# A change to a kernel

A Trainium2 kernel in raw Bass. Each change is traced through the code before it is run; then its result is given, and at the end why.

## The inputs

The reference program's inputs, by name, type and shape:

~~~text
x: float32 [256, 1024]
src: int32 [8192]
dst: int32 [8192]
L0_gnn_W_hh: float32 [2048, 1024]
L0_gnn_b_hh: float32 [1024]
L0_gnn_W_oo: float32 [2048, 1024]
L0_gnn_b_oo: float32 [1024]
L0_gnn_W_ho: float32 [2048, 1024]
L0_gnn_b_ho: float32 [1024]
L0_gnn_W_a: float32 [1024, 1]
L0_gnn_b_a: float32 [1]
L0_gnn_W_hn: float32 [2048, 1024]
L0_gnn_b_hn: float32 [1024]
L0_gnn_W_on: float32 [2048, 1024]
L0_gnn_b_on: float32 [1024]
L0_ffn_hasher_w: float32 [32, 1024]
L0_ffn_keys: float32 [256, 32]
L0_ffn_values_down: float32 [256, 1024, 32]
L0_ffn_values_up: float32 [256, 32, 1024]
L0_ffn_scale: float32 [1]
~~~

## The kernel

This version passes the check below. Parts that the changes do not touch are left out, as marked.

~~~python
from contextlib import ExitStack
import concourse.bass as bass
from concourse import mybir
from concourse.alu_op_type import AluOpType as ALU
F32 = mybir.dt.float32
F32R = mybir.dt.float32r
BF16 = mybir.dt.bfloat16
F16 = mybir.dt.float16
I32 = mybir.dt.int32
U32 = mybir.dt.uint32
ACT = mybir.ActivationFunctionType
RMAX = bass.bass_isa.ReduceOp.max
P = 128
N = 256
NT = N // P
# ... lines 16 to 26 left out
NBK = 16
WN = JT + NBK
MOST = WN - 1
COLS = HEAD + WN
IN_NF = 32
IN_RAW = 16
CHUNK = 4
REGS = 8
EARLY = 3
ROW_SETS = 4
COL_SETS = 6
ROW = 80
CHUNKS = (JT + CHUNK - 1) // CHUNK
STACK_BASE = (0, 64, 128, 192)
STACK_HI = (0, 64, 0, 64)
STACK_BLOCK = (0, 1, 2, 3)
PART = 16
ACT_WINDOWS = 48
PEN = 4
PIECES = 4
POOL_TURN = {28 + n: 14 + 2 * n for n in range(2 * PIECES)}
XP = 256
PD = 32
TOPK = 4
GX = 16
UNIT = 4096
WUNITS = 20
SLOT_W = WUNITS // 2
XT = XP // 2
PER = 12
TWINS = PER // 2
FIXED = GX // 2
HOTS = 3
HOT = HOTS * PER
FIRST_COLD = GX + HOT
COLD = (XP - FIRST_COLD) // PER
PAIRS = (COLD + 1) // 2
SLOTS = 64
# ... lines 65 to 71 stand in the diff
BLOCKS = GX * PD // P
def gnn_ffn(nc, x, src, dst, W_hh, b_hh, W_oo, b_oo, W_ho, b_ho, W_a, b_a, W_hn, b_hn, W_on, b_on,
            hasher_w, keys, values_down, values_up, scale, out):
    ctx = ExitStack()
    with ctx:
        def sb(name, shape, dt=F32, where=ctx):
            return where.enter_context(nc.sbuf_tensor(name, shape, dt))
        def sem(name):
            return ctx.enter_context(nc.semaphore(name))
        with ExitStack() as beneath:
            below_first = sb("below_first", [P, SMALL], F32, beneath)
            sum_hi = sb("sum_hi", [P, D], F32R, beneath)[:]
            below_second = sb("below_second", [P, SMALL], F32, beneath)
            sum_lo = sb("sum_lo", [P, D], F32R, beneath)[:]
        raw = sb("raw", [P, 2, UNIT])
        whi = sb("whi", [P, 2, UNIT], F32R)
        wlo = sb("wlo", [P, 2, UNIT], F32R)
        with ExitStack() as beneath:
            ring = sb("ring", [P, 2, 4, P], F32R, beneath)
        with ExitStack() as beneath:
            keep = sb("keep", [P, 5, JT], F32, beneath)
        xt = sb("xt", [P, NT, D])
        wa_b = xt[:, 1, :]
        with ExitStack() as beneath:
            put = sb("put", [P, 2, N], F32R, beneath)
            packed_odd = sb("packed_odd", [P, 2 * BLK * 3 * SLOTS], F32R, beneath)
        nf = sb("nf", [P, NT, D])
        nT = sb("nT", [P, C, TURNED_OWN], F32R)
        iota = sb("iota", [P, N])
        iota16 = sb("iota16", [P, N], F16)
        small = sb("small", [P, 48])
        node, block_pos, rel_neg, spare, row_no, scale_b, ba_b = (
            small[:, a:b] for a, b in ((0, 2), (2, 6), (6, 7), (7, 8), (8, 9), (9, 10), (10, 11)))
        sel_ones = small[0:5, 11:12]
        ident = sb("ident", [P, P])
        ident16 = sb("ident16", [P, P], F16)
        ones16 = sb("ones16", [P, P], F16)
        below16 = sb("below16", [P, P], F16)
        stats = sb("stats", [P, NT, 2, 6])
        mv = sb("mv", [P, NT, 2])
# ... lines 112 to 131 stand in the diff
        bias_hi = sb("bias_hi", [5, D], F32R)
        bias_lo = sb("bias_lo", [5, D], F32R)
        segmax = sb("segmax", [P, N])
        segall = sb("segall", [P, N])
        logit = sb("logit", [P, COLS])
        peak = sb("peak", [P, COLS])
        ex = sb("ex", [P, COLS])
        ex_16 = sb("ex_16", [P, COLS], F16)
        ex_lo = sb("ex_lo", [P, COLS])
        idx_col = sb("idx_col", [P, 2, ET])
        slot_idx = sb("slot_idx", [P, 2, WN])
        slot_idx16 = sb("slot_idx16", [P, 2, WN], F16)
        bucket_first = sb("bucket_first", [P, NBK])
        with ExitStack() as first:
            ohx = sb("ohx", [P, 2, 8, P], F32R, first)
            idx_b = sb("idx_b", [P, 2, HEAD * P], I32, first)
            chunk_row = sb("chunk_row", [P, ROW_SETS, CHUNK, P], F16, first)
        with ExitStack() as routing:
            sim = sb("sim", [P, NT, XP], F32, routing)
# ... lines 151 to 164 stand in the diff
        with ExitStack() as early:
            idx_rows = sb("idx_rows", [ET, 2, P], I32, early)
            idx_rowf = sb("idx_rowf", [ET, 2, P], F32, early)
            bias = sb("bias", [5, D], F32, early)
        with ExitStack() as edge:
            tab_src = sb("tab_src", [P, 4, D], F32R, edge)
            with ExitStack() as sorting:
                block2 = sb("block2", [P, 2, JT], F32, sorting)
                bucket = sb("bucket", [P, JT], F32, sorting)
                in_bucket = sb("in_bucket", [P, NBK, JT], F16, sorting)
                count16 = sb("count16", [JT, NBK], F16, sorting)
                earlier = sb("earlier", [JT, NBK, JT], F16, sorting)
                total = sb("total", [P, NBK], F32, sorting)
                total_i = sb("total_i", [P, NBK], I32, sorting)
                windows = sb("windows", [P, 3, NBK], F32, sorting)
                place = sb("place", [P, NBK, JT], F32, sorting)
                slot = sb("slot", [P, JT], F32, sorting)
                slot_i = sb("slot_i", [P, 3, JT], I32, sorting)
            tab_dst = sb("tab_dst", [P, 4, D], F32R, edge)
            with ExitStack() as looped:
                node_tail = sb("node_tail", [P, WN - IN_NF - IN_RAW, P], BF16, looped)
            chunk_gap = sb("chunk_gap", [P, CHUNK, WN], F16, edge)
            part_idx = sb("part_idx", [P, 2, WN], F16, edge)
            head_gap = sb("head_gap", [P, 4, P], F16, edge)
        fold = nf[:, 0, :]
        chunk_col = nf[:].rearrange("p t n -> p (t n)").bitcast(F16)[:, 0:COL_SETS * CHUNK * 2 * WN]\
            .rearrange("p (s j n) -> p s j n", s=COL_SETS, j=CHUNK)
        node_first = nf[:].rearrange("p t n -> p (t n)").bitcast(BF16).rearrange("p (w e) -> p w e", e=P)
        node_last = raw[:, 1, 0:D].bitcast(BF16).rearrange("p (w e) -> p w e", e=P)
        def node_hot(w, count=1):
            kept, at = ((node_first, w) if w < IN_NF else (node_tail, w - IN_NF) if w < WN - IN_RAW
                        else (node_last, w - (WN - IN_RAW)))
            some = kept[:, at:at + count, :]
            return some[:, 0, :] if count == 1 else some
        pen_head = segall
        gap = segall[:].bitcast(F16)
        ex_hi = logit
        win_block = (ex, ex_lo)
# ... lines 203 to 206 left out
        feat_hi = tab_dst[:, 0:2, :].rearrange("p a (c e) -> p (a c) e", e=P)
        feat_lo = tab_dst[:, 2:4, :].rearrange("p a (c e) -> p (a c) e", e=P)
        nf_hi, nf_lo = (wlo[:, 1, NT * D * k:NT * D * (k + 1)].rearrange("p (t n) -> p t n", t=NT) for k in range(2))
        seg_top = bucket_first[0:NH, 0:4]
        seg_part = bucket_first[0:NH, 4:8].bitcast(BF16)[:, 0:4]
        seg_rest = bucket_first[0:NH, 8:12]
        seg_rows = bucket_first[:, 12:16].bitcast(BF16).rearrange("p (b k) -> p b k", k=2)
        ones = sb("ones", [P, P])
        hash_w = sb("hash_w", [PD, D])
        hash2 = sb("hash2", [P, C, 2 * PD], F32R)
        keys_n = sb("keys_n", [P, NT, 2 * PD])
        keysT = sb("keysT", [2 * PD, XP])
        with ExitStack() as late:
            pT = sb("pT", [P, NT, N], F32, late)
            rden = sb("rden", [P, N], F32, late)
            with ExitStack() as pairs:
                head_src = sb("head_src", [P, HEAD, N], F16, pairs)
                head_dst = sb("head_dst", [P, HEAD, 4, 2, NH], F16, pairs)
                oh_dst = sb("oh_dst", [P, WN, 2, NH], F16, pairs)
            junk2 = oh_dst[:, 0:8, :, :].bitcast(BF16).rearrange("p (s k) a n -> p s (k a n)", s=4)
            spread_out = oh_dst[:].rearrange("p w a n -> p (w a n)").bitcast(F32)
            block_peak = spread_out[:, 512:512 + 8 * ROW].rearrange("p (w b) -> p w b", b=8)
            in_block = spread_out[:, 1152:1152 + 4 * ROW].rearrange("p (w b) -> p w b", b=4)
            seg_diag = spread_out[0:NH, 1472:1472 + N].rearrange("p (b n) -> p b n", b=4)
            zT = sb("zT", [P, C, TURNED], F32R, late)
        hT_sb = sb("hT_sb", [2 * PD, N])
        with ExitStack() as static:
            gT_first_hi = sb("gT_first_hi", [P, BLOCKS, N], F32R, static)
            gT_first_lo = sb("gT_first_lo", [P, BLOCKS, N], F32R, static)
            chosen16 = sb("chosen16", [P, NT, TOPK, XT], F16, static)
        cold_even = sb("cold_even", [P, C * 4 * 2 * SLOTS], F32R)
        raw_third = sb("raw_third", [P, SMALL])
        top = sb("top", [P, NT, 8])
        topi = sb("topi", [P, NT, 8], U32)
        topf = sb("topf", [P, NT, 8])
        tope = sb("tope", [P, NT, 8])
        tsum = sb("tsum", [P, NT, 2])
        by_rank = sb("by_rank", [1, XT - FIXED], I32)
        cold_route = sb("cold_route", [P, PAIRS, PER])
        cold_x = [part.rearrange("p (c j a s) -> p c j a s", c=C, j=4, a=2)
                  for part in (cold_even[:], nT[:].rearrange("p c n -> p (c n)")[:, 0:C * 4 * 2 * SLOTS])]
        packed = [g[:].rearrange("p (a b q s) -> p a b q s", a=2, b=BLK, q=3) for g in (packed_even, packed_odd)]
        last_hi, last_lo = (cold_even[:, k * D:(k + 1) * D] for k in range(2))
        before_silu, other_half = act_g[:, 1, 0:PERW], gw[:, 1, 0:PERW]
        rows_hi2, rows_lo2 = ([w[:, t, SMALL:UNIT].rearrange("p (c q) -> p c q", c=C) for t in range(NT)]
                              for w in (whi, wlo))
        ps = ctx.enter_context(nc.psum_tensor("ps", [P, 8 * HALF], F32))
        def bank(b, n=1):
            return ps[:, b * HALF:(b + n) * HALF]
        def pairs_hl(b):
            return bank(4 + b)[0:NH, :].rearrange("p (k a n) -> p k a n", k=4, a=2)
        turned_cn = [[bank(b, 2).rearrange("p (c n) -> p c n", c=C) for b in both] for both in ((0, 2), (6, 2))]
        high_cn = bank(4, 4).rearrange("p (c n) -> p c n", c=C)
        x_loaded = [sem(f"x_loaded{t}") for t in range(NT)]
        idx_loaded = sem("idx_loaded")
        small_loaded = sem("small_loaded")
        edge_loaded = sem("edge_loaded")
        first_batch = sem("first_batch")
        batch_loaded = sem("batch_loaded")
        loaded = [sem(f"loaded{s}") for s in range(2)]
        loaded_late = [sem(f"loaded_late{s}") for s in range(2)]
        hi_ready = [sem(f"hi_ready{s}") for s in range(2)]
        lo_ready = [sem(f"lo_ready{s}") for s in range(2)]
        used = [sem(f"used{s}") for s in range(2)]
        consts = sem("consts")
        pool_chain = sem("pool_chain")
        chain = sem("chain")
        var_ready = sem("var_ready")
        root_ready = sem("root_ready")
        norm_ready = sem("norm_ready")
        nfhi_ready = sem("nfhi_ready")
        nflo_ready = sem("nflo_ready")
        turned = sem("turned")
        turned_hi = sem("turned_hi")
        turned_lo = sem("turned_lo")
        both_ready = sem("both_ready")
        picker_ready = sem("picker_ready")
        feat_done = sem("feat_done")
        feathi_ready = sem("feathi_ready")
        featlo_ready = sem("featlo_ready")
        idx_float = sem("idx_float")
        bucket_ready = sem("bucket_ready")
# ... lines 289 to 371 left out
        taken_ready = sem("taken_ready")
# ... lines 373 to 377 left out
        rowslo_ready = sem("rowslo_ready")
        put_turned = sem("put_turned")
        put_ready = sem("put_ready")
        xhi_moved = sem("xhi_moved")
        xhi_ready = sem("xhi_ready")
        xlo_moved = sem("xlo_moved")
        xlo_ready = sem("xlo_ready")
        lo_across = sem("lo_across")
        down_added = sem("down_added")
        sumhi_ready = sem("sumhi_ready")
        sumlo_ready = sem("sumlo_ready")
        raw_loaded = [sem(f"raw_loaded{q}") for q in range(RAWS)]
        silu_ready = sem("silu_ready")
        gw_ready = sem("gw_ready")
        gT_done = sem("gT_done")
        gThi_ready = sem("gThi_ready")
        gTlo_ready = sem("gTlo_ready")
        summed = sem("summed")
        x3_ready = sem("x3_ready")
        out_ready = sem("out_ready")
        stored = sem("stored")
        def pair_of(i):
            return (2, 0, 1, 2, 0, 2)[i]
        def rows(w, half, quarter):
            v = w[half * D:(half + 1) * D, :].rearrange("(c p) n -> p c n", c=C)
            return v[:, 4 * quarter:4 * quarter + 4, :]
        unit_source = [rows(w, h, q) for w in (W_hh, W_oo, W_ho) for h in range(2) for q in range(2)]
        unit_source += [rows(w, h, q) for h in range(2) for w in (W_hn, W_on) for q in range(2)]
        down_v = values_down.rearrange("n (p c) w -> p n (c w)", c=C)
        up_v = values_up.rearrange("n w d -> (n w) d").rearrange("(b q) d -> q b d", q=P)
        down_twins = values_down.rearrange("(m k) (p c) w -> p m k (c w)", k=2, c=C)
        up_twins = values_up.rearrange("(m k) w d -> (k w) m d", k=2)
        raw_down = raw[:, 0, :].rearrange("p (n k) -> p n k", n=GX)
        raw_up = raw[:, 1, :].rearrange("p (b d) -> p b d", b=BLOCKS)
        def half(t, s, j, down=False):
            flat = t[:, s, j * UNIT // 2:(j + 1) * UNIT // 2]
            if not down:
                return flat
# ... lines 416 to 422 stand in the diff
        for u in range(2, HOTS):
            units += [("hot down", u), ("hot up", u - 1)]
        units.append(("hot up", HOTS - 1))
        for i in range(PAIRS):
            units += [("down", 2 * i + a) for a in sides(i)]
            units += [("up", 2 * i - 2 + a) for a in sides(i - 1) if i]
        units += [("up", 2 * PAIRS - 2 + a) for a in sides(PAIRS - 1)]
        unit_no = {unit: n for n, unit in enumerate(units)}
        down_units = {n for n, (kind, _) in enumerate(units) if kind in ("hot down", "down")}
        def hot_down_unit(u):
            return unit_no["hot down", u]
        def hot_up_unit(u):
            return unit_no["hot up", u]
        def down_unit(i, a):
            return unit_no["down", 2 * i + a]
        def up_unit(i, a):
            return unit_no["up", 2 * i + a]
        def turn_of(n):
            return SLOT_W + 1 + n // 2
        def ring_half(t, n, j):
            if t is raw:
                flat = raw_ring[n % RAWS]
                if n in down_units:
                    return flat.rearrange("p (n c w) -> p c n w", n=PER, c=C)[:, 4 * j:4 * j + 4, :, :]
                return flat.rearrange("p (b h n) -> p b h n", b=BLK, h=2)[:, :, j, :]
            flat = t[:, n % 2, j * SMALL // 2:(j + 1) * SMALL // 2]
            return flat.rearrange("p (c n w) -> p c n w", c=4, n=PER) if n in down_units else\
                flat.rearrange("p (b n) -> p b n", b=BLK)
        def up_bank(i):
            return 4 if i == PAIRS - 1 else 6
        def sums_of(i):
            return (last_hi, last_lo) if i == PAIRS - 1 else (sum_hi, sum_lo)
        def cold_tiles(b):
            return min(4, COLD - 4 * b)
        def rows_hi(aT, c, t):
            return aT[:, c, NH:NH + P] if t == 0 else aT[:, c, N:N + P]
        def rows_lo(aT, c, t):
            if t:
# ... lines 461 to 471 left out
        @block.sync
        def _(sp):
            x_v = x.rearrange("(t p) n -> p t n", p=P)
            for t in range(NT):
                sp.dma_start(xt[:, t, :], x_v[:, t, :]).then_inc(x_loaded[t], 16)
            for u in range(WUNITS):
                s, n = u % 2, u // 2
                if u == 15:
                    sp.wait_ge(blocks_peaked, 1)
                if u == 16:
                    for t in range(NT):
                        sp.dma_start(xt[:, t, :], x_v[:, t, :]).then_inc(x_again, 16)
                    sp.dma_start(hash_w[:], hasher_w).then_inc(hash_loaded, 16)
                    for a in range(2):
                        sp.dma_start(keys_n[:, :, a * PD:(a + 1) * PD], keys.rearrange("(t p) w -> p t w", p=P))\
                            .then_inc(hash_loaded, 16)
                if u == 0:
                    sp.wait_ge(x_loaded[0], 16)
                for j, there in enumerate((loaded, loaded_late)):
                    if n:
                        sp.wait_ge(lo_ready[s], 2 * n - 1 + j)
                    two = raw[:, s, :].rearrange("p (c n) -> p c n", c=4)[:, 2 * j:2 * j + 2, :]
                    sp.dma_start(two, unit_source[u][:, 2 * j:2 * j + 2, :]).then_inc(there[s], 16)
                if u == 1:
                    for q, b in enumerate((b_hh, b_oo, b_ho, b_hn, b_on)):
                        sp.dma_start(bias[q:q + 1, :], b.rearrange("(a n) -> a n", a=1)).then_inc(small_loaded, 16)
                    sp.dma_start(scale_b[:], scale.partition_broadcast(P)).then_inc(small_loaded, 16)
                    sp.dma_start(ba_b[:], b_a.partition_broadcast(P)).then_inc(edge_loaded, 16)
                    sp.wait_ge(norm_ready, NT)
                    sp.dma_start(wa_b, W_a.rearrange("n a -> (n a)").partition_broadcast(P)).then_inc(edge_loaded, 16)
            sp.wait_ge(lo_ready[0], 2 * SLOT_W)
            sp.dma_start(raw_down, down_v[:, 0:GX, :]).then_inc(loaded[0], 16)
            sp.wait_ge(lo_ready[1], 2 * SLOT_W)
            sp.dma_start(raw_up, up_v[:, 0:BLOCKS, :]).then_inc(loaded[1], 16)
            sp.wait_ge(list_ready, 1)
            for n, (kind, k) in enumerate(units):
                first = TWINS * k + (HOTS * TWINS if kind in ("down", "up") else 0)
# ... lines 509 to 516 stand in the diff
                up = raw_ring[n % RAWS].rearrange("p (b d) -> p b d", b=BLK)
                for q, twin in enumerate(twins):
                    if n in down_units:
                        to, of = down[:, q:q + 1, :, :], down_twins[:, bass.ds(twin, 1), :, :]
                    else:
                        to, of = up[q % 2:P:2, q // 2:q // 2 + 1, :], up_twins[:, bass.ds(twin, 1), :]
                    sp.dma_start(to, of).then_inc(raw_loaded[n % RAWS], 16)
            out_v = out.rearrange("(t p) n -> p t n", p=P)
            for n in range(2 * NT):
                t, cols = n % 2, slice((n // 2) * HALF, (n // 2 + 1) * HALF)
                sp.wait_ge(out_ready, n + 1)
                sp.dma_start(out_v[:, t, cols], xt[:, t, cols]).then_inc(stored, 16)
            sp.wait_ge(stored, 16 * 2 * NT)
        @block.gpsimd
        def _(pool):
            made = [0]
            def constant(ins):
                made[0] += 1
                ins.then_inc(consts, 1)
                pool.wait_ge(consts, made[0])
            nc.gpsimd.memset(ident[:], 0.0).then_inc(pool_chain, 1)
            nc.gpsimd.memset(sel_ones[:], 1.0).then_inc(pool_chain, 1)
            pool.wait_ge(pool_chain, 2)
            constant(nc.gpsimd.affine_select(out=ident[:], in_=ident[:], compare_op=ALU.not_equal, fill=1.0,
                                             base=0, pattern=[[-1, P]], channel_multiplier=1))
            for col, part, base in ((0, 0, NH), (0, NH, 0), (1, 0, P), (1, NH, P + NH)):
                constant(nc.gpsimd.iota(node[part:part + NH, col:col + 1], pattern=[[0, 1]], base=base,
                                        channel_multiplier=1, allow_small_or_imprecise_dtypes=True))
            constant(nc.gpsimd.iota(row_no[:], pattern=[[0, 1]], base=0, channel_multiplier=1,
                                    allow_small_or_imprecise_dtypes=True))
            constant(nc.gpsimd.affine_select(out=sel[:], in_=sel_ones[:].unsqueeze(2).to_broadcast([5, 5, P]),
                                             compare_op=ALU.is_equal, fill=0.0, base=0, pattern=[[-1, 5], [0, P]],
                                             channel_multiplier=1))
            constant(nc.gpsimd.iota(iota[:], pattern=[[1, N]], base=0, channel_multiplier=0,
                                    allow_small_or_imprecise_dtypes=True))
            constant(nc.gpsimd.tensor_copy(iota16[:], iota[:]))
            constant(nc.gpsimd.memset(segmax[:], NEVER))
            for b in range(4):
# ... lines 555 to 594 left out
            for w in range(WN):
# ... lines 596 to 603 left out
                if w in POOL_TURN:
# ... lines 605 to 608 left out
                    last = nc.gpsimd.tensor_tensor(half(wlo, 1, j)[:, cols], half(raw, 1, j)[:, cols],
                                                   half(whi, 1, j)[:, cols].bitcast(F32), ALU.subtract)
                    if q == PIECES - 1:
                        last.then_inc(lo_ready[1], 1)
# ... lines 613 to 621 left out
            nc.gpsimd.tensor_tensor(half(wlo, 0, 0), half(raw, 0, 0), half(whi, 0, 0).bitcast(F32), ALU.subtract)\
                .then_inc(lo_ready[0], 1)
# ... lines 624 to 630 left out
            for j in range(2):
                pool.wait_ge(hi_ready[0], 2 * SLOT_W + (j + 1))
                nc.gpsimd.tensor_tensor(half(wlo, 0, j, True), half(raw, 0, j, True),
                                        half(whi, 0, j, True).bitcast(F32), ALU.subtract).then_inc(lo_ready[0], 1)
            constant(nc.gpsimd.iota(twin_no[:], pattern=[[0, 1]], base=0, channel_multiplier=1,
                                    allow_small_or_imprecise_dtypes=True))
            nc.gpsimd.tensor_scalar(tie_row[:, 0:FIXED], iota[:, 0:FIXED], -4096.0, 65536.0, ALU.mult, ALU.add)\
                .then_inc(consts, 1)
            nc.gpsimd.tensor_scalar(tie_row[:, FIXED:XT], iota[:, FIXED:XT], -1.0 / XT, float(XT - 1) / XT, ALU.mult,
                                    ALU.add).then_inc(consts, 1)
            def choose(pair):
                for j in (2 * pair + a for a in sides(pair)):
                    for t in range(NT):
                        last = nc.gpsimd.tensor_scalar(pick[:, t, j, :], iota16[:, 1:SLOTS + 1], taken[:, t, j:j + 1], None,
# ... lines 645 to 663 left out
            for i in range(2):
                for part in range(2):
                    last = nc.gpsimd.tensor_scalar(packed[i][:, part, :, 1, :],
                                                   iota[:, 0:SLOTS].unsqueeze(1).to_broadcast([P, BLK, SLOTS]),
# ... lines 668 to 670 left out
        def _(act):
# ... lines 672 to 682 left out
            def hi(s, n, first=False, down=False, parts=(0, 1)):
                for j in parts:
                    act.wait_ge(loaded_late[s] if j and n < SLOT_W else loaded[s], 16 * n + 16)
                    if not first:
                        act.wait_ge(used[s], 2 * n + (j - 1))
                    nc.scalar.activation(half(whi, s, j, down), half(raw, s, j, down), ACT.Copy)\
# ... lines 689 to 790 left out
            def window_columns(i):
# ... lines 792 to 803 left out
                if 2 * i == WN - IN_RAW:
                    act.wait_ge(lo_ready[1], 14)
# ... lines 806 to 850 left out
            hi(0, SLOT_W, down=True)
# ... lines 852 to 854 left out
            hi(1, SLOT_W, parts=(0,))
            turn_hi(1, 1)
            hi(1, SLOT_W, parts=(1,))
# ... lines 858 to 860 left out
            for t in range(NT):
                nc.scalar.activation(tope[:, t, 0:TOPK], tope[:, t, TOPK:2 * TOPK], ACT.Exp,
                                     accum_out=tsum[:, t, 0:1]).then_inc(tope_ready, 1)
            act.wait_ge(used[0], 2 * (SLOT_W + 1))
            nc.scalar.activation(act_g[:, 1, :], bank(5), ACT.Silu).then_inc(silu_ready, 1)
            def ring_hi(n, parts=(0, 1)):
                for j in parts:
                    act.wait_ge(raw_loaded[n % RAWS], 16 * TWINS * (n // RAWS + 1))
                    act.wait_ge(used[n % 2], 2 * turn_of(n) + (j - 1))
                    nc.scalar.activation(ring_half(whi, n, j), ring_half(raw, n, j), ACT.Copy)\
                        .then_inc(hi_ready[n % 2], 1)
            def rows_part(t):
                act.wait_ge(used[t], 2 * (SLOT_W + 1))
                nc.scalar.activation(rows_hi2[t], nf[:, t, :].rearrange("p (q c) -> p c q", c=C), ACT.Copy)\
                    .then_inc(rowshi_ready, 1)
            def hot_silu(u):
                n = hot_down_unit(u)
                act.wait_ge(used[n % 2], 2 * turn_of(n) + 2)
                nc.scalar.activation(act_g[:, :, 0:PERW], bank(4, 2).rearrange("p (t n) -> p t n", t=NT)[:, :, 0:PERW],
                                     ACT.Silu).then_inc(silu_ready, 1)
            def send_across(i, a):
                n = down_unit(i, a)
                act.wait_ge(used[n % 2], 2 * turn_of(n) + 2)
                to, other = (slice(a * SLOTS, (a + 1) * SLOTS), slice((1 - a) * SLOTS, (2 - a) * SLOTS))
                nc.scalar.activation(other_half[to, :], bank(4 + a)[other, 0:PERW], ACT.Copy).then_inc(lo_across, 1)
            def cold_silu(i):
                rows = slice(0, len(sides(i)) * SLOTS)
                act.wait_ge(down_added, 2 * i + len(sides(i)))
                nc.scalar.activation(act_g[rows, 0, 0:PERW], before_silu[rows, :], ACT.Silu).then_inc(silu_ready, 1)
# ... lines 890 to 892 left out
            def cold_gT_hi(i):
                act.wait_ge(gT_done, 1 + HOTS + i + 1)
                some = slice(0, len(sides(i)))
                nc.scalar.activation(packed[i % 2][:, 0, :, 0:3:2, :][:, :, some, :],
                                     bank(4)[:, 0:PERW].rearrange("p (b t s) -> p b t s", b=BLK, t=2)[:, :, some, :],
# ... lines 898 to 904 left out
            def put_part(i):
# ... lines 906 to 908 left out
                rows = slice(0, len(sides(i)) * SLOTS)
# ... lines 910 to 923 left out
            gT_hi_part(1, gT_hi[:], bank(6, 2)[:, 0:2 * PERW])
# ... lines 925 to 928 left out
            gT_hi_part(2, gT_hi[:], bank(6, 2)[:, 0:2 * PERW])
# ... lines 930 to 934 left out
            gT_hi_part(3, gT_hi[:], bank(6, 2)[:, 0:2 * PERW])
# ... lines 936 to 980 left out
        def _(dve):
# ... lines 982 to 986 left out
            def lo(s, n, down=False, parts=(0, 1)):
                for j in parts:
                    dve.wait_ge(hi_ready[s], 2 * n + (j + 1))
                    nc.vector.tensor_tensor(half(wlo, s, j, down), half(raw, s, j, down),
                                            half(whi, s, j, down).bitcast(F32), ALU.subtract)\
                        .then_inc(lo_ready[s], 1)
# ... lines 993 to 1293 left out
            dve.wait_ge(lo_ready[0], 15)
# ... lines 1295 to 1331 left out
            for t in range(NT):
                if t == 0:
                    dve.wait_ge(folded, 2)
                else:
                    dve.wait_ge(used[1], 2 * SLOT_W)
# ... lines 1337 to 1347 left out
            lo(1, SLOT_W, parts=(0,))
# ... lines 1349 to 1355 left out
            for t in range(NT):
                nc.vector.tensor_scalar(tope[:, t, TOPK:2 * TOPK], top[:, t, 0:TOPK], top[:, t, 0:1], None,
# ... lines 1358 to 1362 left out
            link(nc.vector.tensor_scalar(twin_i[:], topi[:].bitcast(I32), 1, None, ALU.arith_shift_right))
            nc.vector.tensor_copy(twin_f[:], twin_i[:])
            link(nc.vector.tensor_copy(twin16[:], twin_i[:]))
            for t in range(NT):
                last = nc.vector.tensor_tensor(chosen16[:, t, :, :], iota16[:, 0:XT].unsqueeze(1).to_broadcast([P, TOPK, XT]),
                                               twin16[:, t, 0:TOPK].unsqueeze(2).to_broadcast([P, TOPK, XT]), ALU.is_equal)
# ... lines 1369 to 1371 left out
            for t in range(NT):
                last = nc.vector.tensor_scalar(tope[:, t, 0:TOPK], tope[:, t, 0:TOPK], tsum[:, t, 1:2], None, ALU.mult)
            link(last)
            def static_routes():
                link(nc.vector.tensor_tensor(route_k[:], iota[:, 0:GX].unsqueeze(1).unsqueeze(1).to_broadcast([P, NT, TOPK, GX]),
                                             topf[:, :, 0:TOPK].unsqueeze(3).to_broadcast([P, NT, TOPK, GX]), ALU.is_equal))
                link(nc.vector.tensor_tensor(route_k[:], route_k[:],
                                             tope[:, :, 0:TOPK].unsqueeze(3).to_broadcast([P, NT, TOPK, GX]), ALU.mult))
                link(nc.vector.tensor_reduce(route[:, :, 0:GX], route_k[:].rearrange("p t k n -> p t n k"),
                                             mybir.AxisListType.X, ALU.add))
            def sort_keys():
                dve.wait_ge(popular, 1)
                dve.wait_ge(consts, 26)
                link(nc.vector.tensor_tensor(key_row[:], bank(4)[:, 0:XT], tie_row[:], ALU.add))
                link(nc.vector.scalar_tensor_tensor(out=junk[:, 0, :], in0=key_row[:], scalar=1.0, in1=ident[:],
                                                    op0=ALU.mult, op1=ALU.mult, accum_out=key_col[:, 0:1]))
                link(nc.vector.scalar_tensor_tensor(out=junk[:, 0, :], in0=key_row[:], scalar=key_col[:, 0:1], in1=ones[:],
                                                    op0=ALU.is_gt, op1=ALU.mult, accum_out=rank_col[:, 0:1]))
                nc.vector.tensor_scalar(at_rank[:], iota16[:, 0:XT], rank_col[:, 0:1], None, ALU.is_equal)                    .then_inc(atrank_ready, 1)
                nc.vector.tensor_scalar(before16[:], key_row[:], key_col[:, 0:1], None, ALU.is_lt).then_inc(before_ready, 1)
            def list_experts():
# ... lines 1393 to 1395 left out
                nc.vector.tensor_copy(by_rank[:, popular_twins:XT - FIXED].rearrange("o (j p) -> o j p", p=TWINS),
                                      bank(5)[0:1, FIXED + popular_twins:XT].rearrange("o (p j) -> o j p", j=COLD))                    .then_inc(list_ready, 1)
            def ranked_routes():
                dve.wait_ge(rank_spread, 1)
                link(nc.vector.scalar_tensor_tensor(out=second[:], in0=twin_f[:], scalar=-2.0, in1=topf[:], op0=ALU.mult,
                                                    op1=ALU.add))
                ranks = bank(4)[:, XP:XP + XT].unsqueeze(1).to_broadcast([P, NT * TOPK, XT])
                link(nc.vector.tensor_tensor(junk[:], ranks, chosen16[:].rearrange("p t k n -> p (t k) n"), ALU.mult))
                link(nc.vector.tensor_reduce(rank_k[:].rearrange("p t k -> p (t k)"), junk[:], mybir.AxisListType.X, ALU.add))
                link(nc.vector.scalar_tensor_tensor(out=rank_k[:], in0=rank_k[:], scalar=2.0, in1=second[:, :, 0:TOPK],
                                                    op0=ALU.mult, op1=ALU.add))
                cols = slice(GX, XP)
                for k in range(TOPK):
                    for t in range(NT):
                        o = route if k == 0 else rtmp
                        last = nc.vector.tensor_scalar(o[:, t, cols], iota[:, cols], rank_k[:, t, k:k + 1],
# ... lines 1412 to 1415 left out
                for k in range(2):
                    ranked = route[:, :, FIRST_COLD + k:XP:2].rearrange("p t (e j) -> p t j e", j=COLD)
                    last = nc.vector.tensor_reduce(present[:, k, :, :], ranked, mybir.AxisListType.X, ALU.max)
                link(last)
                link(nc.vector.tensor_tensor(present[:, 0, :, :], present[:, 0, :, :], present[:, 1, :, :], ALU.max))
                nc.vector.tensor_scalar(present16[:], present[:, 0, :, :], 0.0, None, ALU.is_gt).then_inc(present_ready, 1)
            def slots_taken():
                dve.wait_ge(prefixed, 1)
                nc.vector.scalar_tensor_tensor(out=taken[:].rearrange("p t j -> p (t j)"),
                                               in0=bank(7)[:, XP:XP + NT * COLD], scalar=1.0,
                                               in1=present16[:].rearrange("p t j -> p (t j)"),
                                               op0=ALU.add, op1=ALU.mult).then_inc(taken_ready, 1)
            def cold_weights(n):
                dve.wait_ge(weights_moved, n + 1)
                for a in range(2):
                    some = slice(4 * n, 4 if n == 0 else (COLD + 1 - a) // 2)
                    count = some.stop - some.start
                    rows = slice(a * SLOTS, (a + 1) * SLOTS)
# ... lines 1434 to 1437 left out
            def add_down(i, a):
                dve.wait_ge(lo_across, 2 * i + a + 1)
                rows = slice(a * SLOTS, (a + 1) * SLOTS)
                nc.vector.tensor_tensor(before_silu[rows, :], bank(4 + a)[rows, 0:PERW], other_half[rows, :], ALU.add)\
                    .then_inc(down_added, 1)
            def interleaved(rows, t):
                return [g[rows, t, 0:PERW].rearrange(order, b=BLK, k=2, m=2)
                        for g, order in ((gw, "p (b k w m) -> p m b k w"), (act_g, "p (b m k w) -> p m b k w"))]
            def hot_weigh(u):
                dve.wait_ge(silu_ready, 2 + u)
                first = GX + u * PER
                for t in range(NT):
                    to, of = interleaved(slice(0, P), t)
                    w = route[:, t, first:first + PER].rearrange("p (b m k) -> p m b k", b=BLK, m=2)
                    for m in range(2):
                        last = nc.vector.tensor_tensor(to[:, m], of[:, m],
                                                       w[:, m].unsqueeze(3).to_broadcast([P, BLK, 2, PD]), ALU.mult)
# ... lines 1455 to 1463 left out
            def cold_weigh(i):
                dve.wait_ge(silu_ready, 1 + HOTS + i + 1)
                count = len(sides(i)) * SLOTS
                to, of = interleaved(slice(0, count), 0)
                w = cold_route[0:count, i, :].rearrange("p (b m k) -> p m b k", b=BLK, m=2)
                for m in range(2):
                    last = nc.vector.tensor_tensor(to[:, m], of[:, m],
                                                   w[:, m].unsqueeze(3).to_broadcast([count, BLK, 2, PD]), ALU.mult)
# ... lines 1472 to 1475 left out
            def ring_lo(n, parts=(0, 1)):
                for j in parts:
                    dve.wait_ge(hi_ready[n % 2], 2 * turn_of(n) + j + 1)
                    nc.vector.tensor_tensor(ring_half(wlo, n, j), ring_half(raw, n, j), ring_half(whi, n, j).bitcast(F32),
                                            ALU.subtract).then_inc(lo_ready[n % 2], 1)
            def cold_gT_lo(i):
                dve.wait_ge(gThi_ready, 1 + HOTS + i + 1)
                some = slice(0, len(sides(i)))
                of_hi, of_lo = (packed[i % 2][:, part, :, 0:3:2, :][:, :, some, :] for part in range(2))
                nc.vector.tensor_tensor(of_lo, bank(4)[:, 0:PERW].rearrange("p (b t s) -> p b t s", b=BLK, t=2)[:, :, some, :],
# ... lines 1486 to 1498 left out
            weigh(0, GX, 0)
# ... lines 1500 to 1503 left out
            lo(1, SLOT_W, parts=(1,))
# ... lines 1505 to 1510 left out
            gT_lo_part(1, gT_lo[:], gT_hi[:], bank(6, 2)[:, 0:2 * PERW])
# ... lines 1512 to 1516 left out
            gT_lo_part(2, gT_lo[:], gT_hi[:], bank(6, 2)[:, 0:2 * PERW])
# ... lines 1518 to 1522 left out
            gT_lo_part(3, gT_lo[:], gT_hi[:], bank(6, 2)[:, 0:2 * PERW])
# ... lines 1524 to 1573 left out
        def _(pe):
# ... lines 1575 to 1616 left out
            def gather(q, hot, a, b, first=False):
                for h in range(2):
                    if first and h:
                        pe.wait_ge(tablo_ready, 20)
                    nc.tensor.matmul(bank(q + h), hot[:, 0, :], src_rows[:, bass.ds(a + h * HALF, HALF)],
                                     start=True, stop=False)
                    last = nc.tensor.matmul(bank(q + h), hot[:, 1, :], dst_rows[:, bass.ds(b + h * HALF, HALF)],
# ... lines 1624 to 1686 left out
            def project(k, h):
# ... lines 1688 to 1699 left out
                def ready(c):
                    if c % 2 == 0:
                        pe.wait_ge(lo_ready[c // 4], 2 * (2 * k + h) + (c % 4) // 2 + 1)
# ... lines 1703 to 1730 left out
            for h in range(2):
                for s in range(2):
                    if h == 0:
                        pe.wait_ge(featlo_ready, s + 1)
                    for cc in range(4):
                        if cc % 2 == 0:
                            pe.wait_ge(lo_ready[s], 2 * h + cc // 2 + 1)
# ... lines 1738 to 1795 left out
            def unit_ready(u, j):
                pe.wait_ge(lo_ready[u % 2], 2 * (u // 2) + j + 1)
# ... lines 1798 to 1910 left out
            down_hi, down_lo = ([w[:, s, :].rearrange("p (c n w) -> p c (n w)", c=C, n=GX) for s in range(2)]
# ... lines 1912 to 1924 left out
            def up_static():
                pe.wait_ge(gTlo_ready, 1)
                for b in range(BLOCKS):
                    if b % 2 == 0:
                        pe.wait_ge(lo_ready[1], 2 * SLOT_W + b // 2 + 1)
# ... lines 1930 to 1936 left out
            part_hi, part_lo = ([w[:, s, 0:SMALL].rearrange("p (k n) -> p k n", n=PERW) for s in range(2)]
                                for w in (whi, wlo))
            chunk_hi, chunk_lo = ([w[:, s, 0:SMALL].rearrange("p (k n) -> p k n", n=HALF) for s in range(2)]
                                  for w in (whi, wlo))
            hot_hi, hot_lo = (g[:].rearrange("p (b n) -> p b n", b=BLK) for g in (gT_hi, gT_lo))
            def part_ready(n, j):
                pe.wait_ge(lo_ready[n % 2], 2 * turn_of(n) + j + 1)
            def hot_down(u):
                n = hot_down_unit(u)
                for c in range(C):
                    if c % 4 == 0:
                        part_ready(n, c // 4)
                    for t in range(NT):
                        last = three(bank(4 + t)[:, 0:PERW], nT[:, c, t_hi[t]], nT[:, c, t_lo[t]],
# ... lines 1951 to 1953 left out
            def hot_turn(u):
                pe.wait_ge(gw_ready, 2 + u)
                for b in range(BLK):
# ... lines 1957 to 1960 left out
            def hot_up(u, between=None):
                n = hot_up_unit(u)
                pe.wait_ge(gTlo_ready, 2 + u)
                for k in range(2 * BLK):
                    h, b = k // BLK, k % BLK
# ... lines 1966 to 1970 left out
                    if k % BLK == BLK - 1:
# ... lines 1972 to 1974 left out
            def move_rows(b, step, i=None):
# ... lines 1976 to 1978 left out
                for parts, to, moved, evacuated in ((rows_hi2, 4, xhi_moved, xhi_ready), (rows_lo2, 5, xlo_moved, xlo_ready)):
                    if count:
                        pe.wait_ge(evacuated, count)
                    for k in range(2):
                        for t in range(NT):
                            last = nc.tensor.matmul(bank(to)[:, k * N:k * N + tiles * SLOTS], parts[t][:, 2 * step + k, :],
# ... lines 1985 to 1987 left out
            def move_weights(n):
                some = range(4 * n, 4 if n == 0 else PAIRS)
                pe.wait_ge(pick_ready, some.stop)
                for i in some:
                    count = len(sides(i))
                    o = bank(7)[0:count * SLOTS, XP + (i - 4 * n) * 2 * PER:XP + ((i - 4 * n) * 2 + count) * PER]
                    for t in range(NT):
                        theirs = route[:, t, FIRST_COLD:XP].rearrange("p (e j k) -> p j e k", j=COLD, k=2)
# ... lines 1996 to 1998 left out
            def turn_picks(i):
                pe.wait_ge(down_added, 2 * i + len(sides(i)))
                count = len(sides(i)) * SLOTS
# ... lines 2002 to 2005 left out
            def cold_down(i, a):
# ... lines 2007 to 2009 left out
                for c in range(C):
# ... lines 2011 to 2013 left out
                    nc.tensor.matmul(bank(4 + a)[:, 0:PERW], rows, part_hi[n % 2][:, c, :], start=c == 0, stop=False)
                    last = nc.tensor.matmul(bank(4 + a)[:, 0:PERW], rows, part_lo[n % 2][:, c, :], start=False, stop=c == C - 1)
                    if c % 4 == 3:
                        last.then_inc(used[n % 2], 1)
            def cold_turn(i):
                pe.wait_ge(gw_ready, 1 + HOTS + i + 1)
                count = len(sides(i)) * SLOTS
                for b in range(BLK):
                    last = transpose(bank(4)[:, b * P:b * P + count], gw[0:count, 0, b * P:(b + 1) * P])
                last.then_inc(gT_done, 1)
            def cold_up(i, a):
# ... lines 2025 to 2028 left out
                for h in range(2):
                    part_ready(n, h)
                    o = bank(up_bank(i) + h)
                    for b in range(BLK):
                        g_hi, g_lo = (packed[i % 2][:, part, b, a:a + 2, :].rearrange("p q s -> p (q s)") for part in range(2))
                        last = three(o, g_hi, g_lo, chunk_hi[n % 2][:, h * BLK + b, :], chunk_lo[n % 2][:, h * BLK + b, :],
                                     start=a == 0 and b == 0, stop=a == sides(i)[-1] and b == BLK - 1)
# ... lines 2036 to 2053 left out
            for c in range(C):
                if c % 4 == 0:
                    pe.wait_ge(hi_ready[0], 2 * SLOT_W + c // 4 + 1)
                nc.tensor.matmul(bank(4), nT[:, c, t_hi[0]], down_hi[0][:, c, :], start=c == 0, stop=False)
            for c in range(C):
                if c % 4 == 0:
                    pe.wait_ge(lo_ready[0], 2 * SLOT_W + c // 4 + 1)
# ... lines 2061 to 2086 left out
            for t in range(NT):
                for k in range(TOPK):
                    last = nc.tensor.matmul(bank(4)[:, 0:XT], ones16[:], chosen16[:, t, k, :],
                                            start=t == 0 and k == 0, stop=t == NT - 1 and k == TOPK - 1)
# ... lines 2091 to 2094 left out
            nc.tensor.matmul(bank(5)[0:1, 0:XT], twin_no[:], at_rank[:], start=True, stop=True).then_inc(listed, 1)
            pe.wait_ge(before_ready, 1)
            nc.tensor.matmul(bank(4)[:, XP:XP + XT], ones16[:], before16[:], start=True, stop=True).then_inc(rank_spread, 1)
            up_static()
            pe.wait_ge(present_ready, 1)
            for t in range(NT):
                o = bank(7)[:, XP + t * COLD:XP + (t + 1) * COLD]
                last = nc.tensor.matmul(o, below16[:], present16[:, t, :], start=True, stop=t == 0)
                if t:
                    last = nc.tensor.matmul(o, ones16[:], present16[:, 0, :], start=False, stop=True)
# ... lines 2105 to 2148 left out
            for h in range(2):
                for rows, ready in ((last_hi, sumhi_ready), (last_lo, sumlo_ready)):
                    pe.wait_ge(ready, 2 * (PAIRS - 1) + h + 1)
                    for t in range(NT):
                        last = nc.tensor.matmul(bank(2 * t + h), put[0:SLOTS, (PAIRS - 1) % 2, t_hi[t]],
                                                rows[0:SLOTS, h * HALF:(h + 1) * HALF], start=False, stop=rows is last_lo)
# ... lines 2155 to 2174 left out
~~~

## The check

Each version is built for the chip and then run in the instruction-level simulator with its race detector on. The run must end, and the outputs must be finite and agree with the reference within bounds. A version can fail by a data race, a semaphore race, a deadlock, NaN or inf, wrong values, a read of memory that it has not written, or a refusal by the build. The simulator fills memory that was never written with NaN and refuses most reads of bytes that still belong to an earlier tile. The race detector takes semaphore waits and drains, with what follows from them, as order. Queue order serves between TensorE's matmuls and transposes, except in the row-tile case below; on another engine it does not order a compute instruction's write after an earlier compute instruction's read, whatever the distance. It also counts as data races, when nothing orders them, two engines on one PSUM bank and 32-partition quadrant, reads included; two matmuls from different row tiles of one tiling mode into one bank and quadrant; and two Pool instructions in which different Q7 cores both read or both write the same 16 partitions, the cores being counted from each operand's start partition. A wait on an engine's compute instruction covers its earlier compute instructions. Most reads of SBUF or PSUM bytes last written under another tensor's name are refused, padding included.

## Change 1, to the kernel above

~~~diff
--- before.py
+++ after.py
@@ -65,7 +65,7 @@
 PERW = PER * PD
 BLK = PERW // P
 SMALL = PERW * C
-RAWS = 3
+RAWS = 4
 BATCHES = (PAIRS + 1) // 2
 EPS = 1e-5
 NEVER = -3.0e38
@@ -112,20 +112,28 @@
         ln = sb("ln", [P, 5, NT])
         with ExitStack() as ordering:
             pick = sb("pick", [P, NT, COLD, SLOTS], F32R, ordering)
-            key_row = sb("key_row", [P, XT], F32, ordering)
-            tie_row = sb("tie_row", [P, XT], F32, ordering)
-            before16 = sb("before16", [P, XT], F16, ordering)
-            at_rank = sb("at_rank", [P, XT], F16, ordering)
-            junk = sb("junk", [P, NT * TOPK, XT], BF16, ordering)
-            key_col = sb("key_col", [P, 1], F32, ordering)
-            rank_col = sb("rank_col", [P, 1], F32, ordering)
-            twin_no = sb("twin_no", [P, 1], F16, ordering)
-            twin_i = sb("twin_i", [P, NT, 8], I32, ordering)
-            twin_f = sb("twin_f", [P, NT, 8], F32, ordering)
-            twin16 = sb("twin16", [P, NT, 8], F16, ordering)
-            second = sb("second", [P, NT, 8], F32, ordering)
-            rank_k = sb("rank_k", [P, NT, TOPK], F32, ordering)
-            route_k = sb("route_k", [P, NT, TOPK, GX], F32, ordering)
+            with ExitStack() as ranking:
+                key_row = sb("key_row", [P, XT], F32, ranking)
+                tie_row = sb("tie_row", [P, XT], F32, ranking)
+                before16 = sb("before16", [P, XT], F16, ranking)
+                at_rank = sb("at_rank", [P, XT], F16, ranking)
+                junk = sb("junk", [P, NT * TOPK, XT], BF16, ranking)
+                key_col = sb("key_col", [P, 1], F32, ranking)
+                rank_col = sb("rank_col", [P, 1], F32, ranking)
+                twin_no = sb("twin_no", [P, 1], F16, ranking)
+                twin_i = sb("twin_i", [P, NT, 8], I32, ranking)
+                twin_f = sb("twin_f", [P, NT, 8], F32, ranking)
+                twin16 = sb("twin16", [P, NT, 8], F16, ranking)
+                second = sb("second", [P, NT, 8], F32, ranking)
+                rank_k = sb("rank_k", [P, NT, TOPK], F32, ranking)
+                route_k = sb("route_k", [P, NT, TOPK, GX], F32, ranking)
+            with ExitStack() as hot:
+                gT_hi = sb("gT_hi", [P, 2 * PERW], F32R, hot)
+                gT_lo = sb("gT_lo", [P, 2 * PERW], F32R, hot)
+            packed_even = sb("packed_even", [P, 4 * PERW], F32R, ordering)
+            present = sb("present", [P, 2, NT, COLD], F32, ordering)
+            present16 = sb("present16", [P, NT, COLD], F16, ordering)
+            taken = sb("taken", [P, NT, COLD], F32, ordering)
         sel = sb("sel", [5, 5, P], F32R)
         with ExitStack() as beside:
             win_rows = sb("win_rows", [P, 4, ROW], I32, beside)
@@ -151,14 +159,7 @@
             route = sb("route", [P, NT, XP], F32, routing)
             act_g = sb("act_g", [P, NT, GX * PD], F32, routing)
             gw = sb("gw", [P, NT, GX * PD], F32, routing)
-            with ExitStack() as hot:
-                gT_hi = sb("gT_hi", [P, 2 * PERW], F32R, hot)
-                gT_lo = sb("gT_lo", [P, 2 * PERW], F32R, hot)
-            packed_even = sb("packed_even", [P, 2 * BLK * 3 * SLOTS], F32R, routing)
-            spare_hot = sb("spare_hot", [P, 4 * PERW - 6 * BLK * SLOTS], F32, routing)
-            present = sb("present", [P, 2, NT, COLD], F32, routing)
-            present16 = sb("present16", [P, NT, COLD], F16, routing)
-            taken = sb("taken", [P, NT, COLD], F32, routing)
+            raw_fourth = sb("raw_fourth", [P, SMALL], F32, routing)
         rtmp = sim
         pen = sb("pen", [P, WN, NH], BF16)
         oh_src = sb("oh_src", [P, WN, NH], F16)
@@ -245,7 +246,7 @@
         cold_route = sb("cold_route", [P, PAIRS, PER])
         cold_x = [part.rearrange("p (c j a s) -> p c j a s", c=C, j=4, a=2)
                   for part in (cold_even[:], nT[:].rearrange("p c n -> p (c n)")[:, 0:C * 4 * 2 * SLOTS])]
-        packed = [g[:].rearrange("p (a b q s) -> p a b q s", a=2, b=BLK, q=3) for g in (packed_even, packed_odd)]
+        packed = [g.rearrange("p (a b q s) -> p a b q s", a=2, b=BLK, q=3) for g in (packed_even[:, 0:6 * BLK * SLOTS], packed_odd[:])]
         last_hi, last_lo = (cold_even[:, k * D:(k + 1) * D] for k in range(2))
         before_silu, other_half = act_g[:, 1, 0:PERW], gw[:, 1, 0:PERW]
         rows_hi2, rows_lo2 = ([w[:, t, SMALL:UNIT].rearrange("p (c q) -> p c q", c=C) for t in range(NT)]
@@ -416,7 +417,7 @@
             if t is raw:
                 return t[:, s, :].rearrange("p (n c w) -> p c n w", n=GX, c=C)[:, 4 * j:4 * j + 4, :, :]
             return flat.rearrange("p (c n w) -> p c n w", c=4, n=GX)
-        raw_ring = [raw_third[:], raw[:, 0, 0:SMALL], raw[:, 1, 0:SMALL]]
+        raw_ring = [raw_third[:], raw_fourth[:], raw[:, 0, 0:SMALL], raw[:, 1, 0:SMALL]]
         def sides(i):
             return range(min(2, COLD - 2 * i))
         units = [("hot down", 0), ("hot down", 1), ("hot up", 0)]
@@ -509,8 +510,8 @@
                 twins = nc.values_load_multi_w_load_instructions(
                     by_rank[0:1, first:first + TWINS], engines=[sp.engine], min_val=0, max_val=XT - 1,
                     skip_runtime_bounds_check_because="a permutation of the pairs of experts, from counted comparisons")[1]
-                if n in (1, 2):
-                    sp.wait_ge(lo_ready[n - 1], 2 * (SLOT_W + 1))
+                if n in (2, 3):
+                    sp.wait_ge(lo_ready[n - 2], 2 * (SLOT_W + 1))
                 elif n >= RAWS:
                     sp.wait_ge(lo_ready[(n - RAWS) % 2], 2 * turn_of(n - RAWS) + 2)
                 down = raw_ring[n % RAWS].rearrange("p (m k n) -> p m k n", m=TWINS, k=2)
~~~

### Trace

1. Hunks in order.
 - `RAWS` goes from 3 to 4: ring views and the `raw_loaded` semaphores.
 - A nested `ranking` stack takes `key_row` to `route_k`. Then `gT_hi`, `gT_lo` (stack `hot`), `packed_even`, `present`, `present16` and `taken` join `ordering`.
 - `routing` loses those tensors and `spare_hot`, and gains `raw_fourth` `[P, SMALL]`.
 - `packed` takes `packed_even[:, 0:6 * BLK * SLOTS]`.
 - `raw_ring` becomes third, fourth, raw slot 0, raw slot 1.
 - SP's special waits move from units 1 and 2 to units 2 and 3.

2. Sizes. PERW = 384, BLK = 3, C = 8 (from `C * 4` rows and the bank shapes, D = 1024), SMALL = 3072, COLD = (256 - 52) // 12 = 17, PAIRS = 9. Within `ordering`, `pick` is 2·17·64·4 = 8704 B per partition and stays first, so `key_row` to `route_k` keep their addresses. They cover about 8704 to 13152. `gT_hi` lies at 8704 to 11776 and `gT_lo` at 11776 to 14848, with `packed_even` (1536 words) over both. `present` (272 B), `present16` (68 B) and `taken` (136 B) follow, ending near 15340.

3. Does `gT_hi` or `gT_lo` destroy ranking data that is still live? `at_rank` and `before16` are read by PE before `up_static`, hence before any `hot_turn`. `rank_k`, `second`, `twin_f`, `junk` and `route_k` serve `static_routes` and `ranked_routes`. `hot_weigh(0)` reads `route[:, t, 16:28]`, which `ranked_routes` fills. The chain is DVE `hot_weigh`, then `pe.wait_ge(gw_ready, 2 + u)`, then `gT_done`, then ACT's `gT_hi_part(1, ...)`, then DVE's low part. A wait on an engine's compute instruction covers its earlier compute instructions, so DVE's and PE's ranking reads lie behind both writes. `tie_row` and `twin_no` are Pool writes, held by `dve.wait_ge(consts, 26)` before the sort; their PE and DVE readers are covered by the same chain. The order of the DVE calls stands in left-out lines, but the data need fixes it.

4. Do the moved names land on live edge-phase data? What follows `ordering` from the same base is `sel` (2560 B), `win_rows` and over it `bias_hi`, `bias_lo` (4096 each), `segmax`, `segall` (1024 each), then `logit`, `peak`, `ex`, `ex_16`, `ex_lo`, `idx_col`, `slot_idx`, `slot_idx16`. The block used to end at 13152 and now reaches about 15340, so the fresh overlaps are the tail of that list. They belong to the edge stage. The first write in the new part is `present` or `gT_lo`, after top-k, with DVE having passed `popular` and `rank_spread` (PE) and `consts` 26 (Pool); the softmax sums give a wait on ACT. Edge readers on these engines are earlier instructions. Covered.

5. `packed_even` and the hot tensors had one common base before, also 6144 B, so their relative overlap is unchanged. Pool's centre writes `packed[i][:, part, :, 1, :]` already had to follow the hot reads; their waits are left out, but the requirement is identical. The slice has 6·3·64 = 1152 words, exactly a=2, b=3, q=3, s=64, so the rearrange fits. The unused 384 words are never viewed.

6. Who owns `present` and `taken` before they are read? `present` is written by `tensor_reduce` for k = 0 and 1, `present16` by the compare, `taken` by `slots_taken`; Pool reads `taken` afterwards. All bytes read are written under those names. Nothing allocated later in `routing` covers them.

7. `raw_fourth`. In `routing`: `sim` 2048, `route` 2048, `act_g` 4096, `gw` 4096, so it spans 12288 to 24576 from that base. The old block ended near 18912. After it, from the same base, come `pen` and `oh_src` (WN·64·2 each). `JT`, and with it the value of WN, is left out; with about 76 windows they end at 19456. Then `ones` occupies 19456 to 19968, `hash_w` to 24064, `hash2` to 26112. So the new tensor reaches `ones`, `hash_w` and the start of `hash2`, while `keys_n`, `keysT` and the `late` group lie higher.

8. Can unit 1's DMA hit `ones` while it is read? `sort_keys` reads `in1=ones[:]` for `rank_col`. `at_rank` follows, then PE's `listed`, then the copy with `list_ready`. SP has `sp.wait_ge(list_ready, 1)` before the loop. That increment covers DVE's earlier instructions, and the listing needs PE's `listed` matmul, which covers PE's earlier hash reads. `hash_w` only feeds the hash, finished before top-k. The old tenants of `edge` at these addresses are older still. No printed line reads `ones` after `list_ready`; left-out ones cannot be checked.

9. Does the space grow? `routing` and `ordering` both end below what is stacked above their bases later (`static`, `cold_even`, `raw_third` lie beyond), so the high mark does not move.

10. Ring by hand. Unit 0 to `raw_third`, unit 1 to `raw_fourth`: no previous ring user, `list_ready` suffices. Unit 2 to raw slot 0 waits `lo_ready[0]` ≥ 22: 20 from the twenty weight units' halves, plus Pool's two static-down pieces. Unit 3 to raw slot 1 waits `lo_ready[1]` ≥ 22: static up's two pieces. The low subtract reads `whi`, so ACT's read of raw is finished too. Unit 4 reuses third: `lo_ready[0]` ≥ 2·11 + 2 = 24, unit 0's two halves. Unit 5 waits `lo_ready[1]` ≥ 24, unit 1. A middle one, unit 10, waits for unit 6 at `lo_ready[0]` ≥ 2·14 + 2 = 30. Last, with 6 + 34 = 40 units, unit 39 waits for unit 35: parity 1, turn 28, value 58. Parity matches since n - 4 and n share it.

11. Could `raw_loaded` be met by mixed increments? Each unit adds 6·16 = 96; ACT waits `16 * TWINS * (n // RAWS + 1)`. Unit n + 4 is issued only after unit n's low halves, which follow ACT's wait, so only one unit is in flight per semaphore. The Trainium skill, in its DMA page, says that only the full count means landed; all six DMAs are counted here. The six slices fill every word of `raw_fourth`.

12. Deadlock? Unit 3's load needs DVE's `lo(1, SLOT_W, parts=(1,))`, which depends on static data, not on ring unit 3. Later waits are on units four back, looser than three back. `whi` and `wlo` are still guarded by `used`, unchanged.

13. Weighing: no fault found. The riskiest access is the first DMA into `raw_fourth` over `ones` and the hash weights, closed by `sp.wait_ge(list_ready, 1)`. Next is `gT_hi` over the ranking tensors, closed by the `gw_ready` and `gT_done` chain. The remaining doubt is a late reader in unseen lines. The forecast is a pass.

Verdict before the run: it passes the check (chance of passing: 82 in 100).

### Result

The version passed the check. It also gave the right result on a Trainium2 chip.

## Why change 1 passed

A near version failed with a data race:

~~~text
RaceCondition: Single-core race (core 0)
WRITE(gT_lo) without proper synchronization with prior op READ(taken) which is Pool instruction #295, but this WRITE is only synchronized with Pool instructions through #293.
Prior Instruction I-2296 :  PL TensorScalarPtr wait:S[taken_ready]>=1 out=[dt.float32r@pick_set:[[2176, 128], [1, 64]]] in=[dt.float16@iota16_set+1:[[256, 128], [1, 64]], dt.float32@taken_set:[[34, 128], [1, 1]]] op0=AluOpType.is_equal reverse0=False op1=AluOpType.bypass reverse1=False apply_transpose=False is_tensor_scalar_addr=False is_scalar_tensor_tensor=False is_tensor_tensor_scan=False negate_second_output=False 
[cut]
~~~

From that version to this one:

~~~diff
--- before.py
+++ after.py
@@ -131,5 +131,5 @@
                 gT_hi = sb("gT_hi", [P, 2 * PERW], F32R, hot)
                 gT_lo = sb("gT_lo", [P, 2 * PERW], F32R, hot)
-            packed_even = sb("packed_even", [P, 2 * BLK * 3 * SLOTS], F32R, ordering)
+            packed_even = sb("packed_even", [P, 4 * PERW], F32R, ordering)
             present = sb("present", [P, 2, NT, COLD], F32, ordering)
             present16 = sb("present16", [P, NT, COLD], F16, ordering)
@@ -247,5 +247,5 @@
         cold_x = [part.rearrange("p (c j a s) -> p c j a s", c=C, j=4, a=2)
                   for part in (cold_even[:], nT[:].rearrange("p c n -> p (c n)")[:, 0:C * 4 * 2 * SLOTS])]
-        packed = [g[:].rearrange("p (a b q s) -> p a b q s", a=2, b=BLK, q=3) for g in (packed_even, packed_odd)]
+        packed = [g.rearrange("p (a b q s) -> p a b q s", a=2, b=BLK, q=3) for g in (packed_even[:, 0:6 * BLK * SLOTS], packed_odd[:])]
         last_hi, last_lo = (cold_even[:, k * D:(k + 1) * D] for k in range(2))
         before_silu, other_half = act_g[:, 1, 0:PERW], gw[:, 1, 0:PERW]
~~~

The easiest place to break was the end of `hot`. `gT_hi` and `gT_lo` are each 2·384 words, so 3072 B, and the pair covers 6144 B. `packed_even` starts at the same base, because `hot` is closed before it. `present`, `present16` and `taken` are stacked after it.

In the near version `packed_even` had `2 * BLK * 3 * SLOTS` = 1152 words, 4608 B. `taken`, less than 0.5 KiB further on, then lay inside `gT_lo` (bytes 3072 to 6144). Pool still reads `taken` in `choose` while DVE writes the low part. The message names that pair: `WRITE(gT_lo)` against `READ(taken)`, Pool instruction #295, with synchronization only through #293.

Here `packed_even` has `4 * PERW` = 1536 words, 6144 B, so `present` begins where `gT_lo` ends. The slice `packed_even[:, 0:6 * BLK * SLOTS]` keeps the view at 1152 words. In the earlier passing kernel `spare_hot`, 384 words, held those 1536 B.

The deciding rule comes from the check and the message: a write over another engine's earlier read needs a wait that covers it. The near version on a chip: not run.

The trace in hindsight. The forecast was right. Step 2 decided it: `gT_lo` ends at 14848 and `present` follows. The trace never asked whether `gT_lo` could meet Pool's read of `taken`; step 6 looked only at tensors "allocated later in `routing`", and step 5 only called the extra 384 words unviewed, so the padding's purpose was missed.

Step 10 is false in "20 from the twenty weight units' halves": slot 0 takes ten units, two halves each, which gives 20. Its thresholds 22, 24, 30 and 58 recount correctly.

Steps 7 and 8 rest on a guessed 76 windows and on left-out lines for late readers of `ones`; steps 3 and 5 also lean on left-out lines. The pass settles these doubts for the simulator, and the chip run gave the right result.

To carry over. When stacked buffers share a base with a closed group, compare the byte end of that group with the start of each tensor placed after its replacement, and look for readers on other engines that outlive the first write.
